# A change to a kernel

A Trainium2 kernel in raw Bass. Each change is traced through the code before it is run; then its result is given, and at the end why.

## The inputs

From the reference program:

~~~python
kernel_name = 'mk_macaron_d1_jaxref_r4_0318c1'
_drawn_inputs = setup_inputs
def setup_inputs(seed: int=0):
    np.random.seed(seed)
    _w = jnp.asarray
    def _L0_attn_setup():
        import jax, jax.numpy as jnp
        import numpy as np
        NUM_HEADS = 16
        ROPE_BASE = 10000.0
        QK_GAIN_INIT = 12.0
        EPS = 1e-06
        ROPE_MASK = jnp.asarray(np.tile([1.0, 0.0], NUM_HEADS // 2), dtype=jnp.float32)
        def _rope_cos_sin(seqlen, head_dim, dtype):
            half = head_dim // 2
            inv_freq = ROPE_BASE ** (-jnp.arange(0, half, dtype=jnp.float32) / half)
            theta = jnp.arange(seqlen, dtype=jnp.float32)[:, None] * inv_freq[None, :]
            return (jnp.cos(theta).astype(dtype), jnp.sin(theta).astype(dtype))
        def _apply_rope(t, cos, sin):
            d2 = t.shape[-1] // 2
            t1, t2 = (t[..., :d2], t[..., d2:])
            c = cos[None, :, None, :]
            s = sin[None, :, None, :]
            return jnp.concatenate([t1 * c - t2 * s, t1 * s + t2 * c], axis=-1)
        def _unit_norm(t):
            return t * jax.lax.rsqrt(jnp.sum(t * t, axis=-1, keepdims=True) + EPS)
        key = jax.random.key(seed)
        k0, k1, k2 = jax.random.split(key, 3)
        B, S, Dm = (2, 512, 512)
        x = jax.random.normal(k0, (B, S, Dm), dtype=jnp.float32)
        w_qkv = jax.random.normal(k1, (Dm, 3 * Dm), dtype=jnp.float32) * Dm ** (-0.5)
        w_out = jax.random.normal(k2, (Dm, Dm), dtype=jnp.float32) * Dm ** (-0.5)
        q_gain = jnp.full((NUM_HEADS,), QK_GAIN_INIT, dtype=jnp.float32)
        return {'x': x, 'w_qkv': w_qkv, 'w_out': w_out, 'q_gain': q_gain}
    _L0_attn_in = _L0_attn_setup()
    def _L0_ffn_setup():
        import jax, jax.numpy as jnp
        import numpy as np
        DIM_IN = 512
        DIM_HIDDEN = 2048
        key = jax.random.key(seed)
        k_x, k_g, k_u, k_d = jax.random.split(key, 4)
        s_in = 1.0 / np.sqrt(DIM_IN)
        s_hid = 1.0 / np.sqrt(DIM_HIDDEN)
        x = jax.random.normal(k_x, (4, 512, DIM_IN), dtype=jnp.float32)
        w_gate = jax.random.uniform(k_g, (DIM_HIDDEN, DIM_IN), jnp.float32, -s_in, s_in)
        w_up = jax.random.uniform(k_u, (DIM_HIDDEN, DIM_IN), jnp.float32, -s_in, s_in)
        w_down = jax.random.uniform(k_d, (DIM_IN, DIM_HIDDEN), jnp.float32, -s_hid, s_hid)
        return {'x': x, 'w_gate': w_gate, 'w_up': w_up, 'w_down': w_down}
    _L0_ffn_in = _L0_ffn_setup()
    _d = {'L0_attn_x': _L0_attn_in['x'], 'L0_attn_w_qkv': _L0_attn_in['w_qkv'], 'L0_attn_w_out': _L0_attn_in['w_out'], 'L0_attn_q_gain': _L0_attn_in['q_gain'], 'L0_ffn_w_gate': _L0_ffn_in['w_gate'], 'L0_ffn_w_up': _L0_ffn_in['w_up'], 'L0_ffn_w_down': _L0_ffn_in['w_down']}
    _x0 = _d['L0_attn_x']
    _d['L0_attn_x'] = jax.random.normal(jax.random.fold_in(jax.random.key(seed), 1), (8, 512, 512), dtype=_x0.dtype)
    del _x0
    return _d
def setup_inputs(seed=0):
    import zlib
    import numpy as np
    out = dict(_drawn_inputs(seed))
    spreads = {'L0_attn_q_gain': (12.0, 0.2)}
    factors = {}
    for name, (base, spread) in spreads.items():
        noise = np.random.default_rng([zlib.crc32(name.encode()), seed]).standard_normal(out[name].shape)
        drawn = base * np.exp(spread * noise) if base else spread * noise
        out[name] = jnp.asarray(drawn.astype(out[name].dtype))
    for name, factor in factors.items():
        out[name] = (out[name] * factor).astype(out[name].dtype)
    return out
~~~

## The kernel

This version passes the check below. Parts that the changes do not touch are left out, as marked.

~~~python
import concourse.bass as bass
from concourse import mybir
from concourse.alu_op_type import AluOpType as ALU
ACT = mybir.ActivationFunctionType
AX_X = mybir.AxisListType.X
RMAX = bass.bass_isa.ReduceOp.max
F32, F16, BF16, I32 = mybir.dt.float32, mybir.dt.float16, mybir.dt.bfloat16, mybir.dt.int32
P = 128
B, S, D, H = 8, 512, 512, 16
HD = D // H
HID = 2048
KC = D // P
TT = S // P
# ... lines 14 to 20 stand in the diff
VW = 2 * HD + 2
YW = 2 * HD + 1
SW = P * TT * (TT + 1) // 2
LN_EPS, QK_EPS = 1e-5, 1e-6
LEAST = 2.0 ** -60
# ... lines 26 to 28 left out
def build(nc, x, w_qkv, w_out, q_gain, w_gate, w_up, w_down, rope, out):
# ... lines 30 to 33 left out
    WD = sb("WD", 2 * HC * D, F16)[:, :].rearrange("p (s k n) -> p s k n", s=2, k=HC)
# ... lines 35 to 37 left out
    for name, words in (("xa", TT * D), ("xb", TT * D), ("xt", KC * S), ("qt", HH * S // 2),
                        ("kt", HH * S // 2), ("v", TT * HH * VW // 2), ("work", 3332), ("ffn", 2 * TH + 2 * TH),
                        ("xt2", KC * S), ("yt", S * 2), ("xn", D)):
        place[name] = (at, words)
        at += words
    arena = sb("arena", at, F32)
    def words(name, first=0, n=None):
        a, size = place[name]
        n = size - first if n is None else n
        assert first + n <= size
        return arena[:, a + first:a + first + n]
    def halves(name, first=0, n=None):
        return words(name, first, n).bitcast(F16)
    xa = words("xa").rearrange("p (t d) -> p t d", t=TT)
    xb = words("xb").rearrange("p (t d) -> p t d", t=TT)
    xn = [words("xn"), words("qt", 0, D)]
    XT = [halves(n).rearrange("p (s k n) -> p s k n", s=2, k=KC) for n in ("xt", "xt2")]
    YT = [halves(n, 0, 2 * S).rearrange("p (s k n) -> p s k n", s=2, k=2) for n in ("yt", "xt")]
    QT = halves("qt").rearrange("p (h n) -> p h n", h=HH)
    KT = halves("kt").rearrange("p (h n) -> p h n", h=HH)
    V = halves("v").rearrange("p (t h c) -> p t h c", t=TT, h=HH)
# ... lines 59 to 65 stand in the diff
    ropeU = words("work", 4 * D, D // 2)
    ropeV = words("work", 4 * D + D // 2, D // 2)
    STK = halves("work", 5 * D, HH * ST).rearrange("p (h c) -> p h c", h=2 * HH)
    fH = [words("ffn", TH * i, TH) for i in range(2)]
    HP = [[halves("ffn", 2 * TH + TH * q + TH // 2 * i, TH // 2) for q in range(2)] for i in range(2)]
    RAW = [arena[:, 2048 * (i + 1):2048 * (i + 2)].rearrange("p (i d) -> p i d", i=4) for i in range(4)]
    WD32 = arena[:, 2048:2048 + HC * D]
    w0 = place["work"][0]
    assert w0 >= 2048 + HC * D and w0 + KC * 3 * D <= at
# ... lines 75 to 78 left out
    ident = sb("ident", P, F32)
# ... lines 80 to 86 left out
    hscale = sb("hscale", H, F32)
# ... lines 88 to 103 left out
    mhalf = sb("mhalf", 2 * HH, F32)
    ss = sb("ss", 4 * HH, F32)
    ss2 = sb("ss2", 4 * HH, F32)
    rn = sb("rn", 4 * HH, F32)
    mneg = sb("mneg", TT * HH, F32)
    mst = sb("mst", TT * MR, F16)
    yrec = sb("yrec", GH * TT, F32)
    carrier = sb("carrier", 3 * TT, F32)
    lnbias = sb("lnbias", 1, F32)
    psum = nc.alloc_psum_tensor("psum", [P, 8 * 512], F32)
    def ps(b, a=0, n=512):
        return psum[:, b * 512 + a:b * 512 + a + n]
    def ps16(b):
# ... lines 117 to 128 stand in the diff
        def wait(name, n, k, batch=0):
            eng.wait_ge(s[name], it * n + (ahead + batch) * n + k)
        return wait
    def per_step(wait, fill):
        place_of = {fi: j for j, fi in enumerate(stream(fill))}
        def step(name, f, i, back=0):
            j = place_of[f, i] - back
            if fill is not False:
                wait(name, 2 * STEPS, j + 1 - STEPS)
            elif j >= 0:
# ... lines 139 to 145 stand in the diff
        return second[:AHEAD] + first + second[AHEAD:]
    def ffn_units(steps, j):
        n = len(steps)
        down = [("down",) + steps[j - 2]] if j >= 2 else []
        gate, up = ([[(name,) + steps[j]] for name in ("gate", "up")] if j < n else ([], []))
        units = [gate, up, down] if down and down[0][2] == HC else [down, gate, up]
        if 1 <= j <= n:
            units[0] = units[0] + [("gated",) + steps[j - 1]]
            units[1] = units[1] + [("parts",) + steps[j - 1]]
        if down and down[0][2] % HC == HC - 1:
            units[2] = units[2] + [("residual", down[0][1], down[0][2] // HC)]
        if j > n:
            units = [units[0] + units[2]]
        return [u for u in units if u]
    def order(fill):
        o = []
# ... lines 162 to 189 stand in the diff
            o += late.get(i, [])
        pieces = sum(units, [])
        def some(n=1):
            for _ in range(n):
                if pieces:
                    o.extend(pieces.pop(0))
        some(2)
        o += [("stats", 1, 2), ("stats", 1, 3)]
        some(1)
        for hf in range(2):
            for t in range(TT + 1):
                if t < TT:
                    o.append(("qkv", hf, t))
# ... lines 203 to 233 stand in the diff
                if h:
                    o.append(("y out", hf, h - 1))
# ... lines 236 to 252 stand in the diff
            if name in stages:
                stages[name](a, b)
    with nc.Block() as block:
        @block.sync
        def _(sp):
            def half_of(batch, th):
                return batch[th * TH:(th + 1) * TH, :].rearrange("(t p) d -> p t d", p=P)
            sp.dma_start(ropev, rope.rearrange("(t p) c -> p t c", p=P)).then_inc(s["c_in"], 16)
            sp.dma_start(gain[:, 0:H], q_gain.rearrange("(a n) -> a n", a=1).broadcast_to([P, H])).then_inc(s["c_in"], 16)
            for j in range(8):
                w = (w_gate if j < 4 else w_up)[(j % 4) * 512:(j % 4 + 1) * 512, :]
                if j >= 4:
                    sp.wait_ge(s["w_tr"], j - 3)
                sp.dma_start(RAW[j % 4], w.rearrange("(i p) d -> p i d", p=P)).then_inc(s[f"raw{j % 4}"], 16)
                if j == 3:
                    for t in range(4):
# ... lines 269 to 278 stand in the diff
            for th in range(2):
                sp.wait_ge(s["out_ready"], (B - 1) * TT + 2 * th + 2)
                sp.dma_start(half_of(out[B - 1], th), xb[:, 2 * th:2 * th + 2, :]).then_inc(s[f"stored{th}"], 16)
            for th in range(2):
                sp.wait_ge(s[f"stored{th}"], 16 * B)
        @block.gpsimd
        def _(pool):
# ... lines 286 to 290 left out
            for m in (ident, ident16, identb, maskq, maskk):
# ... lines 292 to 295 left out
            for m in (ident, ident16, identb):
# ... lines 297 to 310 left out
            nc.gpsimd.affine_select(out=krv, in_=krv, compare_op=ALU.is_ge, fill=0.0, base=1,
                                    pattern=[[0, 2], [2, GH], [0, S]], channel_multiplier=-1).then_inc(s["sel_done"], 1)
            pool.wait_ge(s["sel_done"], 1)
            def batch(it, ahead, fill):
                wait = per(pool, it, ahead)
                turns = [0]
                def stats(u, t):
                    wait("var_ready", 12, 4 * u + t + 1)
                    nc.gpsimd.tensor_tensor(rstd[:, t:t + 1], var2[:, t:t + 1], mhalf[:, 0:1], ALU.pow).then_inc(s["rstd_ready"], 1)
# ... lines 320 to 343 left out
        def _(act):
            for j in range(8):
# ... lines 346 to 353 left out
                for k in range(KC):
                    nc.scalar.activation(W[:, 0, k, (j % 4) * 512:(j % 4 + 1) * 512], ps((j % 2) * 4 + k), ACT.Copy).then_inc(s["w_hi"], 1)
            act.wait_ge(s["scales"], 1)
            for q in range(4):
                nc.scalar.activation(WD[:, 0, 4 * q:4 * q + 4, :], WD32[:, 2048 * q:2048 * (q + 1)].rearrange("p (k n) -> p k n", n=D),
                                     ACT.Copy, scale=gscale[:, 0:1]).then_inc(s["wd_hi"], 1)
            nc.scalar.activation(WO[:, 0], RAWO.rearrange("p (k n) -> p k n", k=KC), ACT.Copy, scale=gscale[:, 2:3]).then_inc(s["pro_hi"], 1)
            act.wait_ge(s["pro_lo"], 1)
            nc.scalar.activation(WQ[:, 0], RAWQ.rearrange("p (k n) -> p k n", k=KC), ACT.Copy, scale=gscale[:, 1:2]).then_inc(s["pro_hi"], 1)
            def batch(it, ahead, fill):
                wait = per(act, it, ahead)
                step = per_step(wait, fill)
                def split(u, t):
                    if u < 3:
                        wait("xt_ps", 12, 4 * u + t + 1)
                    else:
                        wait("xt_ps", 12, 8 + t + 1, -1)
                    nc.scalar.activation(XT[u // 2][:, 0, :, t * P:(t + 1) * P], ps(3).rearrange("p (k n) -> p k n", k=KC), ACT.Copy).then_inc(s["xt_hi"], 1)
                def qkv_out(hf, t):
# ... lines 373 to 376 left out
                    nc.scalar.activation(qs[b2], ps(0), ACT.Copy, scale=unscale[:, 1:2]).then_inc(s["qs_done"], 1)
                    nc.scalar.activation(qn[b2], ps(0), ACT.Square, scale=unscale[:, 1:2]).then_inc(s["sq_done"], 1)
                    wait("v_ps", 8, i + 1)
                    nc.scalar.activation(V[:, t, :, HD:2 * HD], ps(1, 0, 256).rearrange("p (h c) -> p h c", c=HD),
                                         ACT.Copy, scale=2.0 ** -17).then_inc(s["vhi_done"], 1)
                def stack(hf, t):
                    i = hf * TT + t
                    wait("rope_done", 8, i + 1)
                    if t:
                        wait("kt_ps", 8, i)
                    q3 = qn[t % 2].rearrange("p (h c) -> p h c", c=HD)
                    nc.scalar.activation(STK[:, :, 0:HD], q3, ACT.Copy)
                    nc.scalar.activation(STK[:, 0:HH, HD:2 * HD], q3[:, 0:HH, :], ACT.Copy)
                    nc.scalar.activation(STK[:, HH:2 * HH, 2 * HD:ST], q3[:, HH:2 * HH, :], ACT.Copy).then_inc(s["st_hi"], 1)
                def stack_out(hf, t):
                    wait("qt_ps", 8, hf * TT + t + 1)
                    nc.scalar.activation(QT[0:ST, :, t * P:(t + 1) * P], ps16(2)[0:ST, :].rearrange("p (h n) -> p h n", h=HH),
                                         ACT.Copy).then_inc(s["qt_ev"], 1)
                def max_rows(hf, g):
                    wait("mt_ps", 4, hf * 2 + g + 1)
                    nc.scalar.activation(QT[ST:ST + MR, g * GH, :], ps16(3)[ST:ST + MR, 0:S], ACT.Copy).then_inc(s["mt_copied"], 1)
# ... lines 398 to 411 stand in the diff
                    if k:
                        wait("ynorm_done", 16, k)
                    nc.scalar.activation(Ysb, ps(3, 0, TT * YW).rearrange("p (t c) -> p t c", t=TT), ACT.Copy).then_inc(s["y_copied"], 1)
                def y_turn(hf, g):
                    k = hf * 2 + g
                    wait("yt_ps", 4, k + 1)
                    nc.scalar.activation(YT[hf][:, 0, g, :], ps(3), ACT.Copy).then_inc(s["yt_hi"], 1)
                def gated(f, i):
                    step("gu_ps", f, i)
                    step("h_lo", f, i, 2)
                    nc.scalar.activation(fH[i % 2], ps(4 + i % 2, 0, TH), ACT.Tanh, scale=tscale[:, i % HC:i % HC + 1]).then_inc(s["tanh_done"], 1)
# ... lines 423 to 426 left out
                run({"split": split, "qkv out": qkv_out, "stack": stack, "stack out": stack_out, "max rows": max_rows,
                     "exp": exp, "y out": y_out, "y turn": y_turn, "gated": gated, "parts": parts}, fill)
# ... lines 429 to 433 left out
        def _(dve):
# ... lines 435 to 445 left out
            g0, g1, g2, g3, g4 = (gain[:, i * H:(i + 1) * H] for i in range(5))
# ... lines 447 to 459 left out
            for j in range(8):
# ... lines 461 to 463 left out
                for k in range(KC):
                    dve.wait_ge(s["w_hi"], 4 * j + k + 1)
                    c = slice((j % 4) * 512, (j % 4 + 1) * 512)
                    V_.tensor_tensor(W[:, 1, k, c], ps((j % 2) * 4 + k), W[:, 0, k, c], ALU.subtract).then_inc(s["w_lo"], 1)
# ... lines 468 to 490 left out
            for q in range(4):
                dve.wait_ge(s["wd_hi"], q + 1)
                V_.scalar_tensor_tensor(out=WD[:, 1, 4 * q:4 * q + 4, :].rearrange("p k n -> p (k n)"), in0=WD32[:, 2048 * q:2048 * (q + 1)], scalar=gscale[:, 0:1],
                                        in1=WD[:, 0, 4 * q:4 * q + 4, :].rearrange("p k n -> p (k n)"), op0=ALU.mult, op1=ALU.subtract).then_inc(s["wd_lo"], 1)
            for W, raw, c, m in ((WO, RAWO, 2, 1), (WQ, RAWQ, 1, 2)):
                dve.wait_ge(s["pro_hi"], m)
                V_.scalar_tensor_tensor(out=W[:, 1].rearrange("p k n -> p (k n)"), in0=raw, scalar=gscale[:, c:c + 1],
                                        in1=W[:, 0].rearrange("p k n -> p (k n)"), op0=ALU.mult, op1=ALU.subtract).then_inc(s["pro_lo"], 1)
            LINKS = 3 * TT * 2 + 2 * TT * 2 + 4 + H * 2
            def batch(it, ahead, fill):
                wait = per(dve, it, ahead)
                step = per_step(wait, fill)
                n = [0]
                def link(ins):
                    n[0] += 1
                    ins.then_inc(s["dve_chain"], 1)
                    wait("dve_chain", LINKS, n[0])
# ... lines 508 to 514 stand in the diff
                    V_.bn_stats(stat[:, 6 * t:6 * t + 6], src[:, t, :]).then_inc(s["dve_chain"], 1)
                    wait("dve_chain", LINKS, n[0])
                    V_.memset(carrier[:, 4 * u + t:4 * u + t + 1], 0.0)
                    link(V_.bn_aggr(mv[:, 2 * t:2 * t + 2], stat[:, 6 * t:6 * t + 6]))
                    V_.tensor_scalar(var2[:, t:t + 1], mv[:, 2 * t + 1:2 * t + 2], LN_EPS, 2.0 ** -18, ALU.add, ALU.mult).then_inc(s["var_ready"], 1)
                def norm(u, t):
                    src = (xa, xa, xb, xb)[u]
                    k, batch = (4 * u + t, 0) if u < 3 else (8 + t, -1)
                    wait("rstd_ready", 12, k + 1, batch)
                    if k >= 2 or fill is not False:
                        wait("xt_ps", 12, k - 1, batch)
                    if t % 2 and u == 2:
                        wait("s2_ps", 16, 16)
                    V_.tensor_scalar(xn[t % 2], src[:, t, :], mv[:, 2 * t:2 * t + 1], rstd[:, t:t + 1], ALU.subtract, ALU.mult).then_inc(s["xn_done"], 1)
                def split(u, t):
                    if u < 3:
                        wait("xt_hi", 12, 4 * u + t + 1)
                    else:
                        wait("xt_hi", 12, 8 + t + 1, -1)
                    c = slice(t * P, (t + 1) * P)
                    V_.tensor_tensor(XT[u // 2][:, 1, :, c], ps(3).rearrange("p (k n) -> p k n", k=KC), XT[u // 2][:, 0, :, c], ALU.subtract).then_inc(s["xt_lo"], 1)
# ... lines 536 to 541 left out
                def parts(f, i):
                    step("h_hi", f, i)
                    V_.tensor_tensor(HP[i % 2][1], fH[i % 2], HP[i % 2][0], ALU.subtract).then_inc(s["h_lo"], 1)
                def residual(f, th):
# ... lines 546 to 550 left out
                def qkv_out(hf, t):
# ... lines 552 to 556 left out
                    V_.scalar_tensor_tensor(out=V[:, t, :, 0:HD], in0=ps(1, 0, 256).rearrange("p (h c) -> p h c", c=HD), scalar=2.0 ** -17,
                                            in1=V[:, t, :, HD:2 * HD], op0=ALU.mult, op1=ALU.subtract).then_inc(s["vlo_done"], 1)
                def unit(hf, t):
                    i, b2 = hf * TT + t, t % 2
                    wait("r_ready", 8, i + 1)
                    link(V_.tensor_tensor(rn[:, 16 * b2:16 * b2 + HH], rn[:, 16 * b2:16 * b2 + HH], gain[:, 4 * H + hf * HH:4 * H + (hf + 1) * HH], ALU.mult))
                    V_.tensor_tensor(qn[b2].rearrange("p (h c) -> p h c", c=HD), qs[b2].rearrange("p (h c) -> p h c", c=HD),
                                     rn[:, 16 * b2:16 * b2 + 16].unsqueeze(2).broadcast_to([P, 2 * HH, HD]), ALU.mult).then_inc(s["qn_done"], 1)
                def stack(hf, t):
                    wait("st_hi", 8, hf * TT + t + 1)
                    q3 = qn[t % 2].rearrange("p (h c) -> p h c", c=HD)
                    V_.tensor_tensor(STK[:, 0:HH, 2 * HD:ST], q3[:, 0:HH, :], STK[:, 0:HH, 0:HD], ALU.subtract)
                    V_.tensor_tensor(STK[:, HH:2 * HH, HD:2 * HD], q3[:, HH:2 * HH, :], STK[:, HH:2 * HH, 0:HD], ALU.subtract).then_inc(s["st_lo"], 1)
                def stack_out(hf, t):
                    wait("kt_ps", 8, hf * TT + t + 1)
                    V_.tensor_copy(KT[0:ST, :, t * P:(t + 1) * P], ps16(3)[0:ST, :].rearrange("p (h n) -> p h n", h=HH)).then_inc(s["kt_ev"], 1)
                mnegv = mneg[:, :].rearrange("p (t h) -> p t h", t=TT)
                mstv = mst[:, :].rearrange("p (t h c) -> p t h c", t=TT, c=2)
                def row_max(hf, h):
                    wait("s1_ps", 16, hf * HH + h + 1)
# ... lines 577 to 583 stand in the diff
                        wait("mt_ps", 4, k)
# ... lines 585 to 601 stand in the diff
                def y_turn(hf, g):
                    wait("yt_hi", 4, hf * 2 + g + 1)
                    V_.tensor_tensor(YT[hf][:, 1, g, :], ps(3), YT[hf][:, 0, g, :], ALU.subtract).then_inc(s["yt_lo"], 1)
                def out_residual(_, t):
                    wait("op_ps", TT, t + 1)
                    if t % 2 == 0 and fill:
                        wait(f"stored{t // 2}", 16, 16, -1)
# ... lines 609 to 615 stand in the diff
                batch(it, 1, True)
            batch(0, B, None)
        @block.tensor
        def _(pe):
            T_ = nc.tensor
            def three(o, lhs, rhs, first, last):
                T_.matmul(o, lhs(0), rhs(0), start=first, stop=False)
                T_.matmul(o, lhs(0), rhs(1), start=False, stop=False)
                return T_.matmul(o, lhs(1), rhs(0), start=False, stop=last)
            pe.wait_ge(s["c_made"], 1)
            for j in range(8):
# ... lines 627 to 629 left out
                for k in range(KC):
                    for i in range(4):
                        ins = T_.transpose(ps((j % 2) * 4 + k, i * P, P), RAW[j % 4][:, i, k * P:(k + 1) * P], ident[:, :])
# ... lines 633 to 635 left out
            for m in range(16):
# ... lines 637 to 639 left out
                for i in range(4):
                    ins = T_.transpose(ps(m % 8, i * P, P), RAWD[t][:, (4 * q + i) * P:(4 * q + i + 1) * P], ident[:, :])
# ... lines 642 to 645 left out
            def batch(it, ahead, fill):
                wait = per(pe, it, ahead)
                step = per_step(wait, fill)
                bank3 = [("xt_lo", 12, 10, -1) if fill is not False else None]
                scored = [None]
                def take(last, *reader):
# ... lines 652 to 658 stand in the diff
                    for kc in range(KC):
                        ins = T_.transpose(ps(3, kc * P, P), xn[t % 2][:, kc * P:(kc + 1) * P], ident[:, :])
                    ins.then_inc(s["xt_ps"], 1)
                def half_product(f, i, W, at):
                    th, c = i // HC, i % HC
                    for kc in range(KC):
                        ins = three(ps(4 + i % 2, at, TH), lambda q: W[:, q, kc, c * P:(c + 1) * P],
                                    lambda q: XT[f][:, q, kc, th * TH:(th + 1) * TH], kc == 0, kc == KC - 1)
                    return ins
                def gate(f, i):
                    step("gated", f, i, 2)
                    if i % HC == 0:
                        wait("xt_lo", 12, 8 * f + 2 * (i // HC + 1), -f)
                    half_product(f, i, WG, 0)
                def up(f, i):
                    half_product(f, i, WU, TH).then_inc(s["gu_ps"], 1)
                def down(f, i):
                    th, c = i // HC, i % HC
                    step("h_lo", f, i)
                    if c == 0 and th:
                        wait(("x1_done", "out_ready")[f], TT, 2, -f)
                    elif c == 0 and f == 0 and fill:
                        wait("x2_done", TT, TT, -1)
                    for t in range(2):
                        ins = three(ps(6 * f + t), lambda q: HP[i % 2][q][:, t * P:(t + 1) * P], lambda q: WD[:, q, c, :], c == 0, c == HC - 1)
                    ins.then_inc(s["down_done"], 1)
                def qkv(hf, t):
                    i = hf * TT + t
                    if hf == 0:
                        wait("xt_lo", 12, 4 + t + 1)
                    if t:
# ... lines 690 to 696 stand in the diff
                        ins = three(ps(0).rearrange("p (a n) -> p a n", a=2), lambda q: XT[0][:, q, kc, t * P:(t + 1) * P],
                                    lambda q: WQ[:, q, kc, 0:2 * D].rearrange("p (a n) -> p a n", a=2)[:, :, hf * 256:(hf + 1) * 256], kc == 0, kc == KC - 1)
                    ins.then_inc(s["qk_ps"], 1)
                    for kc in range(KC):
# ... lines 701 to 707 stand in the diff
                        wait("qt_ev", 8, i)
                    for h in range(HH):
                        ins = T_.transpose(ps16(2)[0:ST, h * P:(h + 1) * P], STK[:, h, :], ident16[:, :])
                    ins.then_inc(s["qt_ps"], 1)
                    take(bank3, "kt_ev", 8, i + 1)
                    for h in range(HH):
                        ins = T_.transpose(ps16(3)[0:ST, h * P:(h + 1) * P], STK[:, HH + h, :], ident16[:, :])
                    ins.then_inc(s["kt_ps"], 1)
                def scores_max(hf, h):
                    k = hf * HH + h
                    if h == 0:
                        wait("qt_ev", 8, (hf + 1) * TT)
                        wait("kt_ev", 8, (hf + 1) * TT)
                        scored[0] = None
                    take(scored, "smax_done", 16, k + 1)
                    for t in (3, 2, 0, 1):
                        w = (t + 1) * P
                        T_.matmul(ps(0, QSEG[t], w), QT[0:ST, h, t * P:(t + 1) * P], KT[0:ST, h, 0:w], start=True, stop=False)
                        ins = T_.matmul(ps(0, QSEG[t] + t * P, P), identb[:, :], maskq[:, :], start=False, stop=True)
                    ins.then_inc(s["s1_ps"], 1)
                def max_rows(hf, g):
                    wait("mst_done", 4, hf * 2 + g + 1)
                    take(bank3, "mt_copied", 4, hf * 2 + g + 1)
                    for t in range(TT):
                        ins = T_.transpose(ps16(3)[ST:ST + MR, t * P:(t + 1) * P], mst[:, t * MR:(t + 1) * MR], ident16[:, :])
                    ins.then_inc(s["mt_ps"], 1)
                def scores(hf, h):
# ... lines 735 to 741 stand in the diff
                        ins = T_.matmul(ps(0, KSEG[t], P), identb[:, :], maskk[:, :], start=False, stop=True)
# ... lines 743 to 749 stand in the diff
                            c = KSEG[kt] + (t - kt) * P
                            T_.matmul(ps(3, t * YW, YW), PHI[:, c:c + P], V[:, kt, h, 0:YW], start=kt == 0, stop=False)
                            ins = T_.matmul(ps(3, t * YW + HD, HD + 1), PLO[:, c:c + P], V[:, kt, h, HD:YW], start=False, stop=kt == t)
                    ins.then_inc(s["pv_ps"], 1)
                def y_turn(hf, g):
                    k = hf * 2 + g
# ... lines 756 to 762 stand in the diff
                        ins = three(ps(t % 3), lambda q: YT[kc // 2][:, q, kc % 2, t * P:(t + 1) * P], lambda q: WO[:, q, kc, :], kc == 0, kc == KC - 1)
                    return ins
                def out_part(_, t):
                    if t == 3:
# ... lines 767 to 778 stand in the diff
            with pe.Fori(0, B - 1) as it:
                batch(it, 1, True)
            batch(0, B, None)
_INS = ["L0_attn_x", "L0_attn_w_qkv", "L0_attn_w_out", "L0_attn_q_gain", "L0_ffn_w_gate", "L0_ffn_w_up", "L0_ffn_w_down"]
def rope_table():
# ... lines 784 to 789 left out
def kernel(**inputs):
# ... lines 791 to 795 left out
    for name in _INS:
        a = np.ascontiguousarray(inputs[name])
        arrays[f"in_{name}"] = a
        args.append(nc.dram_tensor(f"in_{name}", a.shape, F32, kind="ExternalInput").ap())
    arrays["rope_table"] = rope_table()
    args.append(nc.dram_tensor("rope_table", (S, 64), F32, kind="ExternalInput").ap())
    args.append(nc.dram_tensor("out", (B, S, D), F32, kind="ExternalOutput").ap())
# ... lines 803 to 805 left out
~~~

## The check

Each version is built for the chip and then run in the instruction-level simulator with its race detector on. The run must end, and the outputs must be finite and agree with the reference within bounds. A version can fail by a data race, a semaphore race, a deadlock, NaN or inf, wrong values, a read of memory that it has not written, or a refusal by the build. The simulator fills memory that was never written with NaN and refuses most reads of bytes that still belong to an earlier tile.

## Change 1, to the kernel above

~~~diff
--- before.py
+++ after.py
@@ -14,7 +14,7 @@
 HC = HID // P
 HH = H // 2
 TH = S // 2
-QKV_UNITS = ((2, 2, 3, 4, 4), (2, 2, 3, 4, 4))
+QKV_UNITS = (2, 2, 3, 3, 1)
 GH = 4
 ST = 3 * HD
 MR = 2 * GH
@@ -59,7 +59,7 @@
     P32 = words("work", 0, SW)
     PHI = halves("work", SW, SW // 2)
     PLO = halves("work", SW + SW // 2, SW // 2)
-    Yf = words("work", 2 * SW, TT * P).rearrange("p (t h c) -> p t h c", t=TT, h=GH)
+    Yf = [w.rearrange("p (t h c) -> p t h c", t=TT, h=GH) for w in (words("work", 2 * SW, TT * P), xn[0])]
     Ysb = words("work", 2 * SW + TT * P, TT * YW).rearrange("p (t c) -> p t c", t=TT)
     qs = [words("work", D * i, D) for i in range(2)]
     qn = [words("work", 2 * D + D * i, D) for i in range(2)]
@@ -117,12 +117,13 @@
         return psum[:, b * 512:(b + 1) * 512].bitcast(F16)
     QSEG = {3: 0, 2: 512, 0: 896, 1: 1024}
     KSEG = {0: 0, 1: 512, 3: 896, 2: 1024}
+    PCOLS = (slice(0, 512), slice(512, SW))
     names = """c_in raw0 raw1 raw2 raw3 down_in qkv_in out_in c_made wscaled wsent w_tr w_hi w_lo
         dn_tr dn_st gmax_in gmax_all scales wd_hi wd_lo sel_done pro_hi pro_lo dve_pro pool_pro
-        x_loaded stored0 stored1 x1_done x2_done out_ready var_ready rstd_ready xn_done xt_ps xt_hi xt_lo
+        x_in0 x_in1 stored0 stored1 x1_done x2_done out_ready var_ready rstd_ready xn_done xt_ps xt_hi xt_lo
         qk_ps v_ps qs_done sq_done vhi_done vlo_done ssq_ready r_ready qn_done rope_done
         st_hi st_lo qt_ps kt_ps qt_ev kt_ev s1_ps smax_done mst_done mt_ps mt_copied mrow_done
-        s2_ps exp_done phi_done plo_done pv_ps y_copied ynorm_done yt_ps yt_hi yt_lo op_ps
+        s2_ps phi_done plo_done pv_ps y_copied ynorm_done yt_ps yt_hi yt_lo op_ps
         gu_ps tanh_done a_done gated h_hi h_lo down_done dve_chain pool_chain"""
     s = {n: nc.alloc_semaphore(n) for n in names.split()}
     def per(eng, it, ahead):
@@ -139,7 +140,7 @@
                 wait(name, 2 * STEPS, j + 1)
         return step
     STEPS = 2 * HC
-    AHEAD = 4
+    AHEAD = 2
     def stream(fill):
         first = [(0, i) for i in range(STEPS)] if fill is not None else []
         second = [(1, i) for i in range(STEPS)] if fill is not False else []
@@ -162,28 +163,27 @@
         steps = stream(fill)
         units = [ffn_units(steps, j) for j in range(len(steps) + 2)]
         if fill is None:
-            before = {0: [("norm", 3, 2)], 1: [("split", 3, 2), ("norm", 3, 3)], 2: [("split", 3, 3)]}
+            before = {0: [("norm", 3, 2), ("turn", 3, 2), ("norm", 3, 3), ("split", 3, 2)], 1: [("turn", 3, 3), ("split", 3, 3)]}
             for j, point in enumerate(units):
                 o += sum(point, []) + before.get(j, [])
             return o
         def point():
             o.extend(sum(units.pop(0), []))
-        lead = [[("norm", 3, 2)], [("split", 3, 2), ("norm", 3, 3)], [("split", 3, 3), ("stats", 0, 0)],
-                [("norm", 0, 0), ("stats", 0, 1)]]
         if fill:
-            for stages in lead:
-                point()
-                o += stages
-            rest = units.pop(0)
-            o += rest.pop(0) + [("split", 0, 0), ("norm", 0, 1), ("split", 0, 1)]
-            o += sum(rest, [])
+            (g0, u0), (a0, g1, u1), (d0, g2, u2) = (units.pop(0) for _ in range(3))
+            o += [("stats", 0, 0)] + g0 + [("norm", 3, 2), ("stats", 0, 1)]
+            o += u0 + [("turn", 3, 2), ("norm", 3, 3), ("split", 3, 2)]
+            o += a0 + g1 + [("turn", 3, 3), ("norm", 0, 0), ("split", 3, 3)]
+            o += u1 + [("turn", 0, 0), ("norm", 0, 1), ("split", 0, 0)]
+            o += d0 + [("turn", 0, 1), ("split", 0, 1)] + g2 + u2
         else:
-            o += [("stats", 0, 0), ("stats", 0, 1), ("norm", 0, 0), ("norm", 0, 1), ("split", 0, 0), ("split", 0, 1)]
+            o += [("stats", 0, 0), ("stats", 0, 1), ("norm", 0, 0), ("turn", 0, 0), ("norm", 0, 1), ("split", 0, 0),
+                  ("turn", 0, 1), ("split", 0, 1)]
             point()
-        late = {0: [("stats", 0, 2)], 1: [("norm", 0, 2), ("stats", 0, 3)], 2: [("split", 0, 2), ("norm", 0, 3)],
-                3: [("split", 0, 3)],
-                HC + 2: [("stats", 1, 0)], HC + 3: [("norm", 1, 0), ("stats", 1, 1)], HC + 4: [("split", 1, 0)],
-                HC + 5: [("norm", 1, 1)], HC + 6: [("split", 1, 1)]}
+        late = {0: [("stats", 0, 2)], 1: [("norm", 0, 2), ("turn", 0, 2), ("stats", 0, 3)],
+                2: [("split", 0, 2), ("norm", 0, 3), ("turn", 0, 3)], 3: [("split", 0, 3)],
+                HC + 2: [("stats", 1, 0)], HC + 3: [("norm", 1, 0), ("turn", 1, 0), ("stats", 1, 1)], HC + 4: [("split", 1, 0)],
+                HC + 5: [("norm", 1, 1), ("turn", 1, 1)], HC + 6: [("split", 1, 1)]}
         for i in range(STEPS + 2):
             if i:
                 point()
@@ -203,31 +203,38 @@
                 if t:
                     o.append(("unit", hf, t - 1))
                 if hf == 0 and t == 0:
-                    o += [("norm", 1, 2), ("norm", 1, 3), ("split", 1, 2), ("split", 1, 3)]
+                    o += [("norm", 1, 2), ("turn", 1, 2), ("norm", 1, 3), ("split", 1, 2)]
                 if t < TT:
                     o.append(("qkv out", hf, t))
-                if hf == 1 and t == 0:
-                    o.append(("y turn", 0, 1))
-                some(QKV_UNITS[hf][t])
+                else:
+                    some(2)
+                if t == 0:
+                    o += [("y turn", 0, 1)] if hf else []
+                    some()
+                    o += [] if hf else [("turn", 1, 3), ("split", 1, 3)]
                 if t:
-                    o += [("stack", hf, t - 1), ("stack out", hf, t - 1)]
+                    o.append(("stack", hf, t - 1))
+                some(QKV_UNITS[t])
+                if t:
+                    o += [("stack turn", hf, t - 1), ("stack out", hf, t - 1)]
+            some()
             for h in range(GH):
                 o += [("scores max", hf, h), ("row max", hf, h)]
+                if h == GH - 1:
+                    o.append(("maxima", hf, 0))
+                    some()
                 some()
             o.append(("max rows", hf, 0))
-            some()
             for h in range(HH):
                 o.append(("scores", hf, h))
-                if h == GH + 1:
-                    o.append(("y turn", hf, 0))
-                    some()
                 if h:
                     o.append(("values", hf, h - 1))
-                if h != GH + 1:
-                    some()
                 o.append(("exp", hf, h))
+                some()
                 if h < GH:
                     o += [("scores max", hf, GH + h), ("row max", hf, GH + h)]
+                    if h == GH - 1:
+                        o.append(("maxima", hf, 1))
                     some(2)
                 else:
                     some()
@@ -236,17 +243,17 @@
                 if h == GH - 1:
                     o.append(("max rows", hf, 1))
                     some()
+                if h == GH + 1:
+                    o.append(("y turn", hf, 0))
             some()
             o += [("values", hf, HH - 1), ("y out", hf, HH - 1)]
         o += [("out part", 0, 0), ("out part", 0, 1), ("y turn", 1, 1)]
-        some()
-        o.append(("out part", 0, 2))
         while pieces:
             some()
-        o += [("out", 0, 0), ("out residual", 0, 0), ("stats", 2, 0),
-              ("out", 0, 1), ("out residual", 0, 1), ("stats", 2, 1), ("norm", 2, 0),
-              ("out", 0, 2), ("out residual", 0, 2), ("stats", 2, 2), ("norm", 2, 1), ("split", 2, 0),
-              ("out part", 0, 3), ("split", 2, 1), ("out", 0, 3), ("out residual", 0, 3), ("stats", 2, 3)]
+        o += [("out part", 0, 2), ("out", 0, 0), ("out residual", 0, 0), ("stats", 2, 0),
+              ("out", 0, 1), ("out residual", 0, 1), ("norm", 2, 0), ("out", 0, 2), ("stats", 2, 1),
+              ("out part", 0, 3), ("turn", 2, 0), ("norm", 2, 1), ("out residual", 0, 2), ("split", 2, 0),
+              ("out", 0, 3), ("turn", 2, 1), ("out residual", 0, 3), ("split", 2, 1), ("stats", 2, 2), ("stats", 2, 3)]
         return o
     def run(stages, fill):
         for name, a, b in order(fill):
@@ -269,10 +276,12 @@
                         sp.dma_start(RAWD[t], w_down[t * P:(t + 1) * P, :]).then_inc(s["down_in"], 16)
             sp.dma_start(RAWQ.rearrange("p (k n) -> p k n", k=KC), w_qkv.rearrange("(k p) n -> p k n", p=P)).then_inc(s["qkv_in"], 16)
             sp.dma_start(RAWO.rearrange("p (k n) -> p k n", k=KC), w_out.rearrange("(k p) n -> p k n", p=P)).then_inc(s["out_in"], 16)
-            sp.dma_start(xa, x[0].rearrange("(t p) d -> p t d", p=P)).then_inc(s["x_loaded"], 16)
+            for th in range(2):
+                sp.dma_start(xa[:, 2 * th:2 * th + 2, :], half_of(x[0], th)).then_inc(s[f"x_in{th}"], 16)
             with sp.Fori(0, B - 1) as it:
-                sp.wait_ge(s["x2_done"], it * TT + TT)
-                sp.dma_start(xa, x[it + 1].rearrange("(t p) d -> p t d", p=P)).then_inc(s["x_loaded"], 16)
+                for th in range(2):
+                    sp.wait_ge(s["x2_done"], it * TT + 2 * th + 2)
+                    sp.dma_start(xa[:, 2 * th:2 * th + 2, :], half_of(x[it + 1], th)).then_inc(s[f"x_in{th}"], 16)
                 for th in range(2):
                     sp.wait_ge(s["out_ready"], it * TT + 2 * th + 2)
                     sp.dma_start(half_of(out[it], th), xb[:, 2 * th:2 * th + 2, :]).then_inc(s[f"stored{th}"], 16)
@@ -398,14 +407,15 @@
                 def exp(hf, h):
                     k = hf * HH + h
                     wait("s2_ps", 16, k + 1)
-                    if k:
-                        wait("plo_done", 16, k)
-                    nc.scalar.activation(P32, ps(0, 0, SW), ACT.Exp, bias=lnbias[:, 0:1],
-                                         scale=hscale[:, k:k + 1]).then_inc(s["exp_done"], 1)
+                    for m, c in enumerate(PCOLS):
+                        if k:
+                            wait("plo_done", 32, 2 * k - 1 + m)
+                        nc.scalar.activation(P32[:, c], ps(0, 0, SW)[:, c], ACT.Exp, bias=lnbias[:, 0:1], scale=hscale[:, k:k + 1])
                     if k:
                         wait("pv_ps", 16, k)
-                    nc.scalar.activation(PHI, ps(0, 0, SW), ACT.Exp, bias=lnbias[:, 0:1],
-                                         scale=hscale[:, k:k + 1]).then_inc(s["phi_done"], 1)
+                    for c in PCOLS:
+                        nc.scalar.activation(PHI[:, c], ps(0, 0, SW)[:, c], ACT.Exp, bias=lnbias[:, 0:1],
+                                             scale=hscale[:, k:k + 1]).then_inc(s["phi_done"], 1)
                 def y_out(hf, h):
                     k = hf * HH + h
                     wait("pv_ps", 16, k + 1)
@@ -508,7 +518,7 @@
                 def stats(u, t):
                     src = (xa, xa, xb)[u]
                     if u == 0:
-                        wait("x_loaded", 16, 16)
+                        wait(f"x_in{t // 2}", 16, 16)
                     else:
                         wait(f"x{u}_done", TT, t + 1)
                     n[0] += 1
@@ -577,7 +587,7 @@
                     for t in range(TT):
                         ins = V_.tensor_reduce(mnegv[:, t, h:h + 1], ps(0, QSEG[t], (t + 1) * P), AX_X, ALU.max, negate=True)
                     ins.then_inc(s["smax_done"], 1)
-                def max_rows(hf, g):
+                def maxima(hf, g):
                     k = hf * 2 + g
                     wait("smax_done", 16, hf * HH + (g + 1) * GH)
                     if k:
@@ -585,17 +595,19 @@
                     src = mnegv[:, :, g * GH:(g + 1) * GH]
                     link(V_.tensor_scalar(mstv[:, :, :, 0], src, 2.0 ** -12, None, ALU.mult))
                     V_.scalar_tensor_tensor(out=mstv[:, :, :, 1], in0=src, scalar=2.0 ** -12, in1=mstv[:, :, :, 0], op0=ALU.mult, op1=ALU.subtract).then_inc(s["mst_done"], 1)
-                    wait("mt_copied", 4, k + 1)
+                def max_rows(hf, g):
+                    wait("mt_copied", 4, hf * 2 + g + 1)
                     V_.tensor_copy(QT[ST:ST + MR, g * GH + 1:(g + 1) * GH, :],
                                    QT[ST:ST + MR, g * GH, :].unsqueeze(1).broadcast_to([MR, GH - 1, S])).then_inc(s["mrow_done"], 1)
                 def exp(hf, h):
-                    wait("phi_done", 16, hf * HH + h + 1)
-                    V_.tensor_tensor(PLO, P32, PHI, ALU.subtract).then_inc(s["plo_done"], 1)
+                    for m, c in enumerate(PCOLS):
+                        wait("phi_done", 32, 2 * (hf * HH + h) + m + 1)
+                        V_.tensor_tensor(PLO[:, c], P32[:, c], PHI[:, c], ALU.subtract).then_inc(s["plo_done"], 1)
                 def y_out(hf, h):
                     wait("y_copied", 16, hf * HH + h + 1)
-                    if h % GH == 0 and hf * HH + h:
-                        wait("yt_ps", 4, (hf * HH + h) // GH)
-                    yv = Yf[:, :, h % GH, :]
+                    if h % GH == 0 and hf:
+                        wait("yt_ps", 4, h // GH + 1)
+                    yv = Yf[h // GH][:, :, h % GH, :]
                     link(V_.reciprocal(yrec[:, 0:TT], Ysb[:, :, 2 * HD]))
                     link(V_.tensor_tensor(yv, Ysb[:, :, 0:HD], Ysb[:, :, HD:2 * HD], ALU.add))
                     V_.tensor_tensor(yv, yv, yrec[:, 0:TT].unsqueeze(2).broadcast_to([P, TT, HD]), ALU.mult).then_inc(s["ynorm_done"], 1)
@@ -609,7 +621,7 @@
                     V_.scalar_tensor_tensor(out=xb[:, t, :], in0=ps(t % 3), scalar=unscale[:, 2:3], in1=xa[:, t, :], op0=ALU.mult, op1=ALU.add).then_inc(s["x2_done"], 1)
                 run({"stats": stats, "norm": norm, "split": split, "gated": gated, "parts": parts, "residual": residual,
                      "qkv out": qkv_out, "unit": unit, "stack": stack, "stack out": stack_out, "row max": row_max,
-                     "max rows": max_rows, "exp": exp, "y out": y_out, "y turn": y_turn, "out residual": out_residual}, fill)
+                     "maxima": maxima, "max rows": max_rows, "exp": exp, "y out": y_out, "y turn": y_turn, "out residual": out_residual}, fill)
                 assert fill is None or n[0] == LINKS, (n[0], LINKS)
             batch(0, 0, False)
             with dve.Fori(0, B - 1) as it:
@@ -652,7 +664,7 @@
                     if last[0]:
                         wait(*last[0])
                     last[0] = reader
-                def norm(u, t):
+                def turn(u, t):
                     k, batch = (4 * u + t, 0) if u < 3 else (8 + t, -1)
                     wait("xn_done", 12, k + 1, batch)
                     take(bank3, "xt_lo", 12, k + 1, batch)
@@ -690,7 +702,7 @@
                         wait("sq_done", 8, i)
                         wait("vlo_done", 8, i)
                     elif hf:
-                        wait("phi_done", 16, HH)
+                        wait("phi_done", 32, 2 * HH)
                     else:
                         wait("x1_done", TT, TT)
                     for kc in range(KC):
@@ -701,7 +713,7 @@
                         ins = three(ps(1, 0, 256), lambda q: XT[0][:, q, kc, t * P:(t + 1) * P],
                                     lambda q: WQ[:, q, kc, 2 * D + hf * 256:2 * D + (hf + 1) * 256], kc == 0, kc == KC - 1)
                     ins.then_inc(s["v_ps"], 1)
-                def stack(hf, t):
+                def stack_turn(hf, t):
                     i = hf * TT + t
                     wait("st_lo", 8, i + 1)
                     if t:
@@ -735,7 +747,7 @@
                     k = hf * HH + h
                     if h % GH == 0:
                         wait("mrow_done", 4, k // GH + 1)
-                    take(scored, "phi_done", 16, k + 1)
+                    take(scored, "phi_done", 32, 2 * (k + 1))
                     for t in (0, 1, 3, 2):
                         w = (TT - t) * P
                         T_.matmul(ps(0, KSEG[t], w), KT[0:ST + MR, h, t * P:(t + 1) * P], QT[0:ST + MR, h, t * P:S], start=True, stop=False)
@@ -743,7 +755,7 @@
                     ins.then_inc(s["s2_ps"], 1)
                 def values(hf, h):
                     k = hf * HH + h
-                    wait("plo_done", 16, k + 1)
+                    wait("plo_done", 32, 2 * (k + 1))
                     take(bank3, "y_copied", 16, k + 1)
                     for t in range(TT):
                         for kt in range(t + 1):
@@ -756,7 +768,7 @@
                     wait("ynorm_done", 16, GH * (k + 1))
                     take(bank3, "yt_lo", 4, k + 1)
                     for t in range(TT):
-                        ins = T_.transpose(ps(3, t * P, P), Yf[:, t].rearrange("p h c -> p (h c)"), ident[:, :])
+                        ins = T_.transpose(ps(3, t * P, P), Yf[g][:, t].rearrange("p h c -> p (h c)"), ident[:, :])
                     ins.then_inc(s["yt_ps"], 1)
                 def out_chunks(t, chunks):
                     for kc in chunks:
@@ -767,12 +779,12 @@
                         wait("x2_done", TT, 1)
                     elif t == 0:
                         wait("yt_lo", 4, 3)
-                        wait("phi_done", 16, 16)
+                        wait("phi_done", 32, 32)
                     out_chunks(t, range(KC - 1))
                 def out_product(_, t):
                     wait("yt_lo", 4, 4)
                     out_chunks(t, [KC - 1]).then_inc(s["op_ps"], 1)
-                run({"norm": norm, "gate": gate, "up": up, "down": down, "qkv": qkv, "stack": stack, "scores max": scores_max,
+                run({"turn": turn, "gate": gate, "up": up, "down": down, "qkv": qkv, "stack turn": stack_turn, "scores max": scores_max,
                      "max rows": max_rows, "scores": scores, "values": values, "y turn": y_turn,
                      "out part": out_part, "out": out_product}, fill)
             batch(0, 0, False)
~~~

### Trace

1. Hunks in order.
   - `QKV_UNITS` is flattened, and `Yf` becomes two buffers, the second being `xn[0]`.
   - `PCOLS` halves the exp columns at 512.
   - `x_loaded` becomes `x_in0`/`x_in1`, and `exp_done` goes.
   - `AHEAD` goes from 4 to 2. `order` is rewritten, with new "turn", "stack turn" and "maxima" stages.
   - x loads by half.
   - ACT and DVE `exp` run in halves, and the `phi_done`/`plo_done` totals become 32.
   - DVE `max_rows` splits in two, and the `y_out` wait changes.
   - PE stages are renamed and their counts doubled.

2. FFN bookkeeping, `AHEAD=2`.
   - `ffn_units` gives j=0: [gate],[up]; j=1: [gated 0],[gate, parts 0],[up]; j=2: [down 0, gated 1],[gate, parts 1],[up]. The unpacking (2, 3, 3) fits.
   - Three units are popped, then 33 in the loop, so j reaches 35. First-stream steps are j=2..33, and the last `down` falls at j=35, so `x1_done` reaches 4 before `("stats", 1, 2)`.
   - `down(0,15)` is j=19, popped at loop i=17. `("stats", 1, 0)` comes at i=18.
   - For fill False, j=17 is popped at i=17 as well.
   - AHEAD is even, so step parity still matches `i % 2` for banks 4/5 and `HP`.

3. Could the new prologue wait on a later item?
   - Bank 3 starts with reader xt_lo 10 of the previous batch. `turn(3,2)` needs it, and the previous tail ends with `split(2,1)`.
   - `turn(3,3)` needs xt_lo 11 and follows `split(3,2)`. `turn(0,0)` needs 12 and follows `split(3,3)`. `turn(0,1)` needs 1 and follows `split(0,0)`.
   - `g2` is `gate(0,0)`, needing xt_lo 2, and follows `split(0,1)`.
   - The `late` list and the fill None list alternate turn and split likewise. No cycle.

4. xn reuse. `norm` waits `xt_ps` k-1, which means turns 0..k-2 are complete. Among the turns, the last reader of `xn[t%2]` is turn k-2. For k=0 in a filled batch, the wait is one below the previous total, covering turn index 10, the last user of `xn[0]`. Covered.

5. `stats(0,0)` now precedes `norm(3,2)`. It writes columns t=0 of `mv` and `var2`; norm reads t=2. `stats(0,2)` comes after `norm(3,2)`. Pool's earlier read of `var2[0]` was closed by `norm(2,0)` waiting `rstd_ready`. Distinct columns.

6. Does `Yf[1]` on `xn[0]` collide? It needs 4*128=512 words, and `xn` has 512.
   - First write: y out (0,4). The last earlier reader is `turn(1,2)`, and DVE passed `split(1,2)` through `xt_hi`, hence `xt_ps`.
   - y out (1,4) waits `yt_ps` 2, which is y turn (0,1). y out (1,0) waits 1, which is y turn (0,0).
   - At the tail `norm(2,0)` overwrites it after y turn (1,1); DVE's `wait("yt_hi", 4, 4)` lies between, and ACT raised that after `yt_ps` 4.

7. `Yf[0]` sits at work words 2560..3072, under `STK` (2560..3328). In hf=1, ACT `stack` writes `STK`; ACT had passed y turn (0,0), which waited `yt_ps` 1. `Ysb` was read by y out (0,7) on DVE before `unit(1,0)`, from which `rope_done` follows. `xn[1]` lies on qt: `norm(1,3)` writes it, and ACT `split(1,3)` waits `xt_ps` 8 before `stack out (0,0)`. Ordered.

8. Exp halves.
   - At k=1, m=0 waits `plo_done` 1 (first half of k=0) and m=1 waits 2. At k=15 the waits are 29 and 30, totals 32 per batch.
   - The P32 activations carry no increment. Both precede the PHI ones on ACT, whose queue the Trainium skill calls strict FIFO. The same shape holds in `stack`, where only the third copy increments `st_hi`.
   - DVE waits `phi_done` 2k+1 then 2k+2, matching the PHI order.
   - Writing PLO over `values(k-1)`: PHI waited `pv_ps` k first, so DVE follows it.
   - PE waits 2(k+1), HH heads become 16, and a whole batch 32. All printed uses are converted.
   - Bank split: columns 0..511 are bank 0, the rest banks 1 and 2. No second engine reads these banks then.

9. At hf=1, ACT `qkv_out` overwrites P32 and PHI words with qs and qn. ACT y out (0,7) waited `pv_ps` 8, which required `plo_done` 16, so both halves of the subtraction are finished.

10. Head loop.
    - `scores max` 4+h waits `phi_done` of h; `exp` h precedes it.
    - `values` h waits `y_copied` h; y out h-1 precedes it.
    - y turn (hf,0) at h=5 needs ynorm 4 and `y_copied` 5; both y outs are earlier.
    - `maxima(hf,0)` follows row max 3, and `maxima(hf,1)` follows row max 7. Its `mt_ps` k wait refers to the previous max rows, which is earlier.
    - `scores` 4 needs `mrow_done` 2, from max rows at h=3. The `link` count is unchanged.

11. Stack. PE `stack_turn` follows the DVE and ACT `stack` items and waits `st_lo`. ACT `stack` t waits `kt_ps` i, raised by the earlier stack turn. `qkv(0,3)` needs xt_lo 8, from `split(1,3)` at t=0. The opening lines of both `qkv_out` stages are left out and unchanged.

12. Tail. PE runs out 2, part 3 (needs x2_done 1), turn (2,0), out 3, turn (2,1). DVE runs residual 0, stats 0, residual 1, norm 0, stats 1, norm 1, residual 2, split 0, residual 3. Turn (2,0) takes yt_lo 4, already past. Turn (2,1) needs xt_lo 9, given after residual 2, which needs op_ps 3. Residual 3 needs op_ps 4, issued before turn (2,1). `split(2,0)` writes XT[1] after all pieces have drained. No cycle.

13. Half loads. `x2_done` 2 means rows t=0,1 of `xa` have been read. `x_in{t//2}` rises 16 per batch, one DMA in flight each, so no mixed counts arise. Semaphore names go two out and two in.

14. Nothing found survives. The riskiest access is `norm(2,0)` writing over `Yf[1]`, closed by `wait("yt_hi", 4, hf * 2 + g + 1)` in DVE `y_turn`. The forecast is a pass, with a small remainder for the unseen lines.

Verdict before the run: it passes the check (chance of passing: 88 in 100).

### Result

The version passed the check.

## Why change 1 passed

A near version deadlocked:

~~~text
DeadlockException: Deadlock detected!
simulate(): machine quiescent with 59 timeline(s) still parked — deadlock:
  core 0 I-11708: parked on SemWait { wait: SyncWait { sync_type: semaphore, id: 131, ant_name: Some("x2_done"), wait_mode: sem_ge_reg, wait_value: None, wait_reg: Some("SP_tmp_81") }, receive_overhead_ns: 0 }
  core 0 I-214: parked on SemWait { wait: SyncWait { sync_type: semaphore, id: 145, ant_name: Some("ssq_ready"), wait_mode: sem_ge_imm, wait_value: Some(5), wait_reg: None }, receive_overhead_ns: 35 }
[cut]
~~~

From that version to this one (the hunks that bear on the fault; 4 others are left out):

~~~diff
--- before.py
+++ after.py
@@ -228,14 +228,8 @@
             for h in range(HH):
                 o.append(("scores", hf, h))
-                if h == GH + 1:
-                    o.append(("exp", hf, h))
-                    some()
-                    o.append(("y turn", hf, 0))
-                    some()
                 if h:
                     o.append(("values", hf, h - 1))
-                if h != GH + 1:
-                    o.append(("exp", hf, h))
-                    some()
+                o.append(("exp", hf, h))
+                some()
                 if h < GH:
                     o += [("scores max", hf, GH + h), ("row max", hf, GH + h)]
@@ -250,4 +244,6 @@
                     o.append(("max rows", hf, 1))
                     some()
+                if h == GH + 1:
+                    o.append(("y turn", hf, 0))
             some()
             o += [("values", hf, HH - 1), ("y out", hf, HH - 1)]
@@ -416,6 +412,7 @@
                             wait("plo_done", 32, 2 * k - 1 + m)
                         nc.scalar.activation(P32[:, c], ps(0, 0, SW)[:, c], ACT.Exp, bias=lnbias[:, 0:1], scale=hscale[:, k:k + 1])
-                        if k and m == 0:
-                            wait("pv_ps", 16, k)
+                    if k:
+                        wait("pv_ps", 16, k)
+                    for c in PCOLS:
                         nc.scalar.activation(PHI[:, c], ps(0, 0, SW)[:, c], ACT.Exp, bias=lnbias[:, 0:1],
                                              scale=hscale[:, k:k + 1]).then_inc(s["phi_done"], 1)
~~~

The easiest place to break is the head loop at `h == GH + 1` (head 5), where the bank 3 transpose "y turn" meets the exponentials. ACT `exp` of head k must pass `wait("pv_ps", 16, k)` before it writes `PHI`, and `pv_ps` 5 comes from PE `values(0,4)`.

The near version's order was scores 5, exp 5, y turn, values 4. PE's y turn left `("yt_lo", 4, 1)` as bank 3's reader, so `values(0,4)` waited for it in `take`. DVE raises `yt_lo` only after `yt_hi`, and ACT's y turn raises `yt_hi` only behind exp 5. That exp waits for `values(0,4)`, so the cycle holds on every schedule.

The passing version runs values 4, exp 5, y out 4, and only then `if h == GH + 1: o.append(("y turn", hf, 0))`. ACT's y turn then precedes exp 6, while PE's y turn precedes values 5, so `yt_lo` 1 arrives. The rule comes from the code: engines take their stages in the one `order` list, and a wait that points forward in it can close a cycle.

The message does not name the pair. Its parked `ssq_ready` 5 and `x2_done` are likely victims, fitting a stop inside the first half. Moving the `pv_ps` wait between activations did not change its value.

The trace in hindsight. The forecast was right. Step 10 decided it, placing y turn after both y outs. It never followed exp's `pv_ps` wait through `values` and `yt_lo`, the cycle the near version hit.

Step 10, "`values` h waits `y_copied` h", is false for three heads in each half. In the first half, values 0 waits `mt_copied` 1, values 3 waits `mt_copied` 2, and values 5 waits `yt_lo` 1.

Step 3, "the previous tail ends with `split(2,1)`", is false: it ends with `("stats", 2, 3)`, though `split(2,1)` is its last split.

Step 11 left the `qkv_out` openings unseen. The pass settles the doubts about deadlock and the reuse of `xn[0]` in the simulator; a chip run is not run.

To carry over. When stages of a shared issue order are moved, follow each engine's waits through the bank's last recorded reader, and check that no stage waits, through another engine, for something queued behind it.
